# A change to a kernel

A Trainium2 kernel in Tile. Each change is traced through the code before it is run; then its result is given, and at the end why.

## The inputs

The reference program's inputs, by name, type and shape:

~~~text
x: float32 [32, 128, 128]
ctx_1024: float32 [32, 128, 128]
L0_xattn_Wq: float32 [128, 128]
L0_xattn_bq: float32 [128]
L0_xattn_Wk: float32 [128, 128]
L0_xattn_bk: float32 [128]
L0_xattn_Wv: float32 [128, 128]
L0_xattn_bv: float32 [128]
L0_xattn_Wo: float32 [128, 128]
L0_xattn_bo: float32 [128]
L0_ffn_conf_w: float32 [8, 128]
L0_ffn_conf_b: float32 [8]
L0_ffn_gate_w: float32 [8, 512, 128]
L0_ffn_up_w: float32 [8, 512, 128]
L0_ffn_down_w: float32 [8, 128, 512]
L0_ffn_wealth: float32 [8]
~~~

## The kernel

This version passes the check below. Lines that stand in the diff are not repeated here, as marked.

~~~python
from contextlib import ExitStack
import concourse.bass as bass
import concourse.tile as tile
from concourse import mybir
from concourse._compat import with_exitstack
from concourse.bass import ds
from concourse.masks import make_identity
F32 = mybir.dt.float32
FR = mybir.dt.float32r
BF = mybir.dt.bfloat16
I32 = mybir.dt.int32
AF = mybir.ActivationFunctionType
ALU = mybir.AluOpType
AX = mybir.AxisListType
PSUM = bass.MemoryType.PSUM
DRAM = bass.MemoryType.DRAM
NB, P, D = 32, 128, 128
# ... lines 18 to 38 stand in the diff
    wp = ctx.enter_context(tc.tile_pool(name="w", bufs=2))
    def bank():
# ... lines 41 to 123 stand in the diff
    V.tensor_scalar(cmean, cmean, 1.0 / D, None, ALU.mult)
    V.tensor_scalar(cwc, confw, cmean, None, ALU.subtract)
    ps = bank()
    PE.transpose(ps[:, :E], cwc, ident[:E, :E])
# ... lines 128 to 340 stand in the diff
                in_=rtg[g][:, i, :], in_offset=None)
# ... lines 342 to 516 stand in the diff
    f = "L0_ffn_"
    t = "L0_xattn_"
    rep = lambda v: A(np.broadcast_to(v, (P, v.shape[-1])))
    return dict(
        x=a["x"],
        ctxT=A(a["ctx_1024"].reshape(NB * P, D).T),
        wqkv=A(np.concatenate([a[t + "Wq"], a[t + "Wk"], a[t + "Wv"]], 1)),
        wo=a[t + "Wo"],
        woT=A(a[t + "Wo"].T),
        brow=rep(np.concatenate([a[t + "bk"], a[t + "bq"], a[t + "bv"]])),
        bo=A(a[t + "bo"].reshape(D, 1)),
        borow=rep(a[t + "bo"]),
# ... lines 529 to 536 stand in the diff
    import concourse.bacc as bacc
    from concourse.bass_utils import run_bass_kernel_spmd
    arrays = layout({k: np.asarray(v) for k, v in inputs.items()})
    nc = bacc.Bacc("TRN2", target_bir_lowering=False, num_devices=1)
    ins, args = {}, []
    for n, v in arrays.items():
        ins[f"in_{n}_dram"] = np.ascontiguousarray(v)
        args.append(nc.dram_tensor(f"in_{n}_dram", v.shape, mybir.dt.from_np(v.dtype), kind="ExternalInput").ap())
    out = nc.dram_tensor("out_0_dram", (NB * P + TT, D), F32, kind="ExternalOutput").ap()
    with tile.TileContext(nc) as tc:
        build(tc, *args, out)
    r = run_bass_kernel_spmd(nc, [ins], core_ids=[0])
    return r.results[0]["out_0_dram"][:NB * P].reshape(NB, P, D)
~~~

## The check

Each version is built for the chip and then run in the instruction-level simulator with its race detector on. The run must end, and the outputs must be finite and agree with the reference within bounds. A version can fail by a data race, a semaphore race, a deadlock, NaN or inf, wrong values, a read of memory that it has not written, or a refusal by the build. The simulator fills memory that was never written with NaN and refuses most reads of bytes that still belong to an earlier tile. Tile gives a tile its slot at its first write; tiles of one tag take their slots in the order in which the code first writes them, while other ready work may be reordered; a deadlock over slots is found when the kernel is built. The race detector takes semaphore waits and drains, with what follows from them, as order. Queue order serves between TensorE's matmuls and transposes, except in the row-tile case below; on another engine it does not order a compute instruction's write after an earlier compute instruction's read, whatever the distance. It also counts as data races, when nothing orders them, two engines on one PSUM bank and 32-partition quadrant, reads included; two matmuls from different row tiles of one tiling mode into one bank and quadrant; and two Pool instructions in which different Q7 cores both read or both write the same 16 partitions, the cores being counted from each operand's start partition. A wait on an engine's compute instruction covers its earlier compute instructions. Most reads of SBUF or PSUM bytes last written under another tensor's name are refused, padding included.

## Change 1, to the kernel above

~~~diff
--- before.py
+++ after.py
@@ -18,21 +18,39 @@
 H, DH = 16, 8
 E, FF = 8, 512
 NC = FF // P
-G = 4
-NG = NB // G
+E, FF = 8, 512
+NC = FF // P
+GS = [8, 8, 8, 8]
 TT = 256
 CAP = NB * P + TT
 PADROW = E * CAP
 RW = D + E + 1
 EPS = 1e-5
-WW = 4 * FF + NC * D
-FULL = [max(0, (g + 1) * G - 7) for g in range(NG - 1)]
+GU = 2 * FF
+WW = GU + NC * D
 NTILES = (2 * NB * P + E * (TT - 1)) // TT
+class Background:
+    def __init__(self):
+        self.q = []
+    def add(self, gen):
+        self.q.append(gen)
+    def step(self, n=1):
+        while n and self.q:
+            try:
+                next(self.q[0])
+                n -= 1
+            except StopIteration:
+                self.q.pop(0)
+    def drain(self):
+        while self.q:
+            self.step()
 @with_exitstack
-def build(ctx, tc, xn_d, ctxT_d, wqkv_d, wo_d, woT_d, brow_d, bo_d, borow_d, confw_d,
-          confb_d, wealth_d, gu_d, dw_d, out):
+def build(ctx, tc, x_d, ctxT_d, wqkv_d, wo_d, woT_d, brow_d, bo_d, borow_d, confw_d,
+          confb_d, wealth_d, w_d, out):
     nc = tc.nc
     V, S, GP, PE, SP = nc.vector, nc.scalar, nc.gpsimd, nc.tensor, nc.sync
+    ET = mybir.EngineType
+    ctx.enter_context(tc.manual_schedule(engines={ET.PE, ET.DVE, ET.Activation, ET.SP}))
     cp = ctx.enter_context(tc.tile_pool(name="c", bufs=1))
     dp = ctx.enter_context(tc.tile_pool(name="d", bufs=1, space=DRAM))
     pp = ctx.enter_context(tc.tile_pool(name="p", bufs=8, space=PSUM))
@@ -41,83 +59,117 @@
         return pp.tile([P, 512], F32, tag="ps", name="ps", bufs=8)
     def C(shape, dt, name):
         return cp.tile(shape, dt, name=name, tag=name)
+    def T(shape, name, bufs=2, dt=F32, tag=None):
+        return wp.tile(shape, dt, name=name, tag=tag or name, bufs=bufs)
     XS = dp.tile([PADROW + TT, RW], F32, name="XS")
-    x_all = C([P, NB, D], F32, "x_all")
-    for b0, b1 in ((0, 4), (4, 16), (16, 32)):
-        SP.dma_start(x_all[:, b0:b1, :], xn_d[b0:b1].rearrange("b p h -> p b h"))
-        if b0 == 0:
-            wqkv = C([P, 3 * D], F32, "wqkv")
-            SP.dma_start(wqkv, wqkv_d)
-            braw = C([P, 3 * D], F32, "braw")
-            SP.dma_start(braw, brow_d)
-            confw = C([E, D], F32, "confw")
-            SP.dma_start(confw, confw_d)
-            wo = C([P, D + E], F32, "wo")
-            SP.dma_start(wo[:, :D], wo_d)
-            woT = C([P, D], F32, "woT")
-            SP.dma_start(woT, woT_d)
-            bo = C([P, 1], F32, "bo")
-            SP.dma_start(bo, bo_d)
-            boraw = C([P, D + E], F32, "boraw")
-            SP.dma_start(boraw[:, :D], borow_d)
-            confb = C([P, E], F32, "confb")
-            SP.dma_start(confb, confb_d)
-            wealth = C([P, E], F32, "wealth")
-            SP.dma_start(wealth, wealth_d)
+    bg = Background()
+    xg, cg = {}, {}
+    def load_x(b0, b1):
+        t = C([P, b1 - b0, D], F32, f"x{b0}")
+        SP.dma_start(t, x_d[b0:b1].rearrange("b p h -> p b h"))
+        for b in range(b0, b1):
+            xg[b] = t[:, b - b0, :]
+    def load_c(b0, b1):
+        t = T([P, 4 * P], "cT", 3)
+        SP.dma_start(t[:, :(b1 - b0) * P], ctxT_d[:, b0 * P:b1 * P])
+        for b in range(b0, b1):
+            cg[b] = t[:, (b - b0) * P:(b - b0 + 1) * P]
+    def load(name, shape, src):
+        t = C(shape, F32, name)
+        SP.dma_start(t, src)
+        return t
+    load_x(0, 2)
+    wqkv = load("wqkv", [P, 3 * D], wqkv_d)
+    confw = load("confw", [E, D], confw_d)
+    braw = load("braw", [P, 3 * D], brow_d)
+    load_c(0, 2)
+    woT = load("woT", [P, D], woT_d)
+    wo = C([P, D + E], F32, "wo")
+    SP.dma_start(wo[:, :D], wo_d)
+    boraw = C([P, D + E], F32, "boraw")
+    SP.dma_start(boraw[:, :D], borow_d)
+    bo = load("bo", [P, 1], bo_d)
+    load_x(2, 8)
+    load_c(2, 4)
+    confb = load("confb", [P, E], confb_d)
+    wealth = load("wealth", [P, E], wealth_d)
     ident = C([P, P], F32, "ident")
     make_identity(nc, ident)
+    ones = C([P, P], BF, "ones")
+    GP.memset(ones, 1.0)
+    b3 = C([P, 3 * D], BF, "b3")
+    GP.memset(b3, 0.0)
+    brow = C([P, 3 * D + E], BF, "brow")
+    GP.memset(brow, 0.0)
+    GP.memset(brow[96:97, 0:256], 1.0)
+    neg1 = C([P, 1], F32, "neg1")
+    GP.memset(neg1, -1.0)
+    bo3 = C([P, D + E], BF, "bo3")
+    GP.memset(bo3, 0.0)
     tri = C([P, P], F32, "tri")
     GP.memset(tri, 1.0)
     GP.affine_select(out=tri, in_=tri, compare_op=ALU.is_ge, fill=0.0, base=0,
                      pattern=[[1, P]], channel_multiplier=-1)
-    stri = C([P, P], BF, "stri")
-    V.tensor_tensor(stri, tri, ident, ALU.subtract)
-    ones = C([P, P], BF, "ones")
-    GP.memset(ones, 1.0)
-    neg1 = C([P, 1], F32, "neg1")
-    GP.memset(neg1, -1.0)
     it_i = C([P, 64], I32, "it_i")
     GP.iota(it_i, pattern=[[1, 64]], base=0, channel_multiplier=0)
-    it = C([P, 64], F32, "it")
-    V.tensor_copy(it, it_i)
-    code = C([P, E], F32, "code")
-    V.tensor_scalar(code, it[:, :E], -1.0, float(E), ALU.mult, ALU.add)
-    ebase = C([P, E], F32, "ebase")
-    V.tensor_scalar(ebase, it[:, :E], float(CAP), None, ALU.mult)
-    thr = C([P, E, 16], F32, "thr")
-    V.tensor_scalar(thr, it[:, 0:16].unsqueeze(1).to_broadcast([P, E, 16]), float(TT), float(TT),
-                    ALU.mult, ALU.add)
-    thr0 = C([P, E, 16], F32, "thr0")
-    V.tensor_scalar(thr0, thr, float(TT), None, ALU.subtract)
     ids = C([P, NB], I32, "ids")
     GP.iota(ids, pattern=[[P, NB]], base=0, channel_multiplier=1)
-    pad = C([P, 2, RW], F32, "pad")
-    GP.memset(pad, 0.0)
-    pid = C([P, 2], I32, "pid")
-    GP.iota(pid, pattern=[[P, 2]], base=NB * P, channel_multiplier=1)
-    zr = C([P, 2, D], F32, "zr")
-    GP.memset(zr, 0.0)
-    SP.dma_start(out[NB * P:NB * P + TT, :].rearrange("(a p) h -> p a h", p=P), zr)
-    V.tensor_copy(pad[:, :, RW - 1:RW].bitcast(I32), pid.unsqueeze(2))
-    def split3(raw, n, name):
-        a0 = wp.tile([P, n], BF, name="a0", tag="ex")
-        r1 = wp.tile([P, n], F32, name="r1", tag="kv")
-        a1 = wp.tile([P, n], BF, name="a1", tag="vc", bufs=3)
-        f = C([P, n], BF, name)
-        V.tensor_copy(a0, raw)
-        V.tensor_tensor(r1, raw, a0, ALU.subtract)
-        V.tensor_copy(a1, r1)
-        GP.memset(f, 0.0)
-        V.tensor_copy(f[0:1, :], a0[0:1, :])
-        V.tensor_copy(f[32:33, :], a1[32:33, :])
-        V.tensor_tensor(f[64:65, :], r1[64:65, :], a1[64:65, :], ALU.subtract)
-        return f
-    brow = C([P, 3 * D + E], BF, "brow")
-    b3 = split3(braw, 3 * D, "b3")
-    GP.memset(brow, 0.0)
-    V.tensor_copy(brow[:, 0:256], b3[:, 0:256])
-    V.tensor_copy(brow[:, 264:392], b3[:, 256:384])
-    GP.memset(brow[96:97, 0:256], 1.0)
+    def rsqrt(y, a, v):
+        V.tensor_scalar(y.bitcast(I32), v.bitcast(I32), -0.5, 1597463007.0, ALU.mult, ALU.add)
+        yield
+        for _ in range(3):
+            V.tensor_tensor(a, y, y, ALU.mult)
+            yield
+            V.scalar_tensor_tensor(a, a, -0.5, v, ALU.mult, ALU.mult)
+            yield
+            V.scalar_tensor_tensor(y, a, 1.5, y, ALU.add, ALU.mult)
+            yield
+    ln1 = {}
+    def norm1(b0, b1, here):
+        n = b1 - b0
+        nm, m2, r, a = (T([P, n], k) for k in ("l1nm", "l1m2", "l1r", "l1a"))
+        if here:
+            for i in range(n):
+                bst = T([P, 6], "bst", 2)
+                mv = T([P, 2], "mv", 2)
+                V.bn_stats(bst, xg[b0 + i])
+                V.bn_aggr(mv, bst)
+                V.tensor_scalar(nm[:, i:i + 1], mv[:, 0:1], -1.0, None, ALU.mult)
+                V.tensor_scalar(m2[:, i:i + 1], mv[:, 1:2], EPS, None, ALU.add)
+        else:
+            for i in range(n):
+                S.activation(T([P, D], "junk", 2), xg[b0 + i], AF.Identity, accum_out=nm[:, i:i + 1])
+                yield
+            V.tensor_scalar(nm, nm, -1.0 / D, None, ALU.mult)
+            yield
+            for i in range(n):
+                S.activation(T([P, D], "junk", 2), xg[b0 + i], AF.Square, bias=nm[:, i:i + 1],
+                             accum_out=m2[:, i:i + 1])
+                yield
+            V.tensor_scalar(m2, m2, 1.0 / D, EPS, ALU.mult, ALU.add)
+            yield
+        yield from rsqrt(r, a, m2)
+        V.tensor_tensor(nm, nm, r, ALU.mult)
+        yield
+        V.tensor_tensor(m2, m2, r, ALU.mult)
+        yield
+        for i in range(n):
+            ln1[b0 + i] = (r[:, i:i + 1], nm[:, i:i + 1], m2[:, i:i + 1])
+    for _ in norm1(0, 2, True):
+        pass
+    def split3(f, raw, n):
+        a0 = T([P, 3 * D], "ex", 2, BF)
+        a1 = T([P, 3 * D], "kv", 2, BF)
+        r1 = T([P, 3 * D], "m")
+        V.tensor_copy(a0[:, :n], raw)
+        V.tensor_tensor(r1[:, :n], raw, a0[:, :n], ALU.subtract)
+        V.tensor_copy(a1[:, :n], r1[:, :n])
+        V.tensor_copy(f[0:1, :], a0[0:1, :n])
+        V.tensor_copy(f[32:33, :], a1[32:33, :n])
+        V.tensor_tensor(f[64:65, :], r1[64:65, :n], a1[64:65, :n], ALU.subtract)
+    split3(b3, braw, 3 * D)
+    V.tensor_copy(brow[0:96, 0:256], b3[0:96, 0:256])
+    V.tensor_copy(brow[0:96, 264:392], b3[0:96, 256:384])
     cmean = C([E, 1], F32, "cmean")
     V.tensor_reduce(cmean, confw, AX.X, ALU.add)
     cwc = C([E, D], F32, "cwc")
@@ -128,213 +180,266 @@
     wq = C([P, D + E], F32, "wq")
     V.tensor_copy(wq[:, D:], ps[:, :E])
     V.tensor_copy(wq[:, :D], wqkv[:, 0:D])
-    ps = bank()
-    PE.matmul(ps[:, :E], lhsT=woT, rhs=wq[:, D:], start=True, stop=True)
-    V.tensor_copy(wo[:, D:], ps[:, :E])
-    borep = C([P, P], F32, "borep")
-    V.tensor_copy(borep, bo.to_broadcast([P, P]))
-    ps = bank()
-    PE.matmul(ps[:, :E], lhsT=borep, rhs=wq[:, D:], start=True, stop=True)
-    V.tensor_copy(boraw[:, D:], ps[:, :E])
-    borow = split3(boraw, D + E, "bo3")
-    W = C([P, E * WW], F32, "W")
-    def prep(e):
-        raw = wp.tile([P, 2 * FF], F32, name="raw", tag="m")
-        SP.dma_start(raw, gu_d[:, e, :])
-        for i in range(2):
-            o = e * WW + 2 * FF * i
-            S.copy(W[:, o:o + FF].bitcast(FR), raw[:, FF * i:FF * i + FF])
-            GP.tensor_tensor(W[:, o + FF:o + 2 * FF].bitcast(FR), raw[:, FF * i:FF * i + FF],
-                             W[:, o:o + FF], ALU.subtract)
-        SP.dma_start(W[:, e * WW + 4 * FF:(e + 1) * WW], dw_d[:, e, :])
-    def rsqrt(v, n, tag):
-        y = wp.tile([P, n], F32, name="rs_y", tag=tag + "y", bufs=2)
-        a = wp.tile([P, n], F32, name="rs_a", tag=tag + "a", bufs=2)
-        V.tensor_scalar(y.bitcast(I32), v.bitcast(I32), -0.5, 1597463007.0, ALU.mult, ALU.add)
-        for _ in range(3):
-            V.tensor_tensor(a, y, y, ALU.mult)
-            V.scalar_tensor_tensor(a, a, -0.5, v, ALU.mult, ALU.mult)
-            V.scalar_tensor_tensor(y, a, 1.5, y, ALU.add, ALU.mult)
-        return y
-    def norm(src, n, tag, pool_bufs=2):
-        mv = wp.tile([P, n, 2], F32, name="mv", tag=tag + "mv", bufs=pool_bufs)
+    def late_setup():
+        ps = bank()
+        PE.matmul(ps[:, :E], lhsT=woT, rhs=wq[:, D:], start=True, stop=True)
+        V.tensor_copy(wo[:, D:], ps[:, :E])
+        borep = T([P, P], "ex")
+        V.tensor_copy(borep, bo.to_broadcast([P, P]))
+        ps = bank()
+        PE.matmul(ps[:, :E], lhsT=borep, rhs=wq[:, D:], start=True, stop=True)
+        V.tensor_copy(boraw[:, D:], ps[:, :E])
+        split3(bo3, boraw, D + E)
+    stri = C([P, P], BF, "stri")
+    it = C([P, 64], F32, "it")
+    code = C([P, E], F32, "code")
+    ebase = C([P, E], F32, "ebase")
+    thr = C([P, E, 16], F32, "thr")
+    thr0 = C([P, E, 16], F32, "thr0")
+    pad = C([P, 2, RW], F32, "pad")
+    pid = C([P, 2], I32, "pid")
+    zr = C([P, 2, D], F32, "zr")
+    base = [C([P, E], BF, "base0")]
+    done = C([P, E], F32, "done")
+    def later_setup():
+        GP.memset(pad, 0.0)
+        GP.iota(pid, pattern=[[P, 2]], base=NB * P, channel_multiplier=1)
+        GP.memset(zr, 0.0)
+        GP.memset(base[0], 0.0)
+        GP.memset(done, 0.0)
+        SP.dma_start(out[NB * P:NB * P + TT, :].rearrange("(a p) h -> p a h", p=P), zr)
+        V.tensor_tensor(stri, tri, ident, ALU.subtract)
+        yield
+        V.tensor_copy(it, it_i)
+        yield
+        V.tensor_scalar(code, it[:, :E], -1.0, float(E), ALU.mult, ALU.add)
+        yield
+        V.tensor_scalar(ebase, it[:, :E], float(CAP), None, ALU.mult)
+        yield
+        V.tensor_scalar(thr, it[:, 0:16].unsqueeze(1).to_broadcast([P, E, 16]), float(TT), float(TT),
+                        ALU.mult, ALU.add)
+        yield
+        V.tensor_scalar(thr0, thr, float(TT), None, ALU.subtract)
+        yield
+        V.tensor_copy(pad[:, :, RW - 1:RW].bitcast(I32), pid.unsqueeze(2))
+        pad_rows(XS[PADROW:PADROW + TT, :])
+        yield
+    st = {}
+    grp = {}
+    for g, n in enumerate(GS):
         for i in range(n):
-            st = wp.tile([P, 6], F32, name="st", tag="st", bufs=4)
-            V.bn_stats(st, src[:, i, :])
-            V.bn_aggr(mv[:, i, :], st)
-        ve = wp.tile([P, n], F32, name="ve", tag=tag + "ve", bufs=pool_bufs)
-        V.tensor_scalar(ve, mv[:, :, 1], EPS, None, ALU.add)
-        r = rsqrt(ve, n, tag)
-        nmr = wp.tile([P, n], F32, name="nmr", tag=tag + "nm", bufs=pool_bufs)
-        V.scalar_tensor_tensor(nmr, mv[:, :, 0], -1.0, r, ALU.mult, ALU.mult)
-        return r, nmr, ve
-    ln1 = {}
-    def ln1_of(b):
-        if b in ln1:
-            return ln1[b]
-        lo, hi = (0, 4) if b == 0 else (b, min(b + 4, NB))
-        r, nmr, ve = norm(x_all[:, lo:hi, :], hi - lo, "l1")
-        s = wp.tile([P, hi - lo], F32, name="s1", tag="l1s", bufs=2)
-        V.tensor_tensor(s, ve, r, ALU.mult)
-        for i in range(lo, hi):
-            ln1[i] = (r[:, i - lo:i - lo + 1], nmr[:, i - lo:i - lo + 1], s[:, i - lo:i - lo + 1])
-        return ln1[b]
-    st = {}
-    ctxT = {}
-    def stage_a(b):
-        if b % 4 == 0:
-            c = wp.tile([P, 4 * P], F32, name="cT", tag="cT", bufs=2)
-            SP.dma_start(c, ctxT_d[:, b * P:(b + 4) * P])
-            ctxT[b // 4] = c
-        r, nmr, s = ln1_of(b)
-        xn = wp.tile([P, D], F32, name="xn", tag="xn", bufs=2)
-        S.activation(xn, x_all[:, b, :], AF.Identity, bias=nmr, scale=r)
+            grp[sum(GS[:g]) + i] = (g, i)
+    x1g, lgg, ssg, m2g, rtg, posg, cnt = {}, {}, {}, {}, {}, {}, {}
+    def norm_x(b):
+        while b not in ln1:
+            bg.step()
+        r, nmr, _ = ln1[b]
+        xn = T([P, D], "xn")
+        S.activation(xn, xg[b], AF.Identity, bias=nmr, scale=r)
         ps = bank()
         PE.transpose(ps[:, :P], xn, ident)
-        xnT = wp.tile([P, P], F32, name="xnT", tag="xnT", bufs=2)
+        xnT = T([P, P], "xnT")
         S.copy(xnT, ps[:, :P])
+        st[b] = dict(xnT=xnT)
+    def qkv(b):
+        d = st[b]
         pa = bank()
+        c = cg[b]
         PE.matmul(pa[:, 0:392], lhsT=ones, rhs=brow, start=True, stop=False)
-        PE.matmul(pa[:, 128:264], lhsT=xnT, rhs=wq, start=False, stop=False)
-        c = ctxT[b // 4][:, (b % 4) * P:(b % 4 + 1) * P]
         PE.matmul(pa[:, 0:128], lhsT=c, rhs=wqkv[:, D:2 * D], start=False, stop=False)
-        PE.matmul(pa[:, 264:392], lhsT=c, rhs=wqkv[:, 2 * D:3 * D], start=False, stop=True)
-        ex = wp.tile([P, 256], F32, name="ex", tag="ex", bufs=2)
+        PE.matmul(pa[:, 264:392], lhsT=c, rhs=wqkv[:, 2 * D:3 * D], start=False, stop=False)
+        PE.matmul(pa[:, 128:264], lhsT=d["xnT"], rhs=wq, start=False, stop=True)
+        ex = T([P, 256], "ex")
         S.activation(ex, pa[:, 0:256], AF.Exp, bias=neg1)
-        vc = wp.tile([P, E + D], F32, name="vc", tag="vc", bufs=3)
+        vc = T([P, E + D], "vc", 4)
         S.copy(vc, pa[:, 256:392])
-        kq = wp.tile([P, 256], F32, name="kq", tag="kq", bufs=3)
+        kq = T([P, 256], "kq", 3)
         V.scalar_tensor_tensor(kq, ex, 1.0, pa[:, 0:256], ALU.min, ALU.max)
-        kv = wp.tile([P, H, DH, DH], F32, name="kv", tag="kv", bufs=2)
+        kv = T([P, DH, H, DH], "kv")
         GP.tensor_tensor(
-            kv, vc[:, E:].rearrange("p (h k) -> p h k", h=H).unsqueeze(3).to_broadcast([P, H, DH, DH]),
-            kq[:, 0:128].rearrange("p (h d) -> p h d", h=H).unsqueeze(2).to_broadcast([P, H, DH, DH]),
+            kv, vc[:, E:].rearrange("p (h k) -> p h k", h=H).unsqueeze(1).to_broadcast([P, DH, H, DH]),
+            kq[:, 0:128].rearrange("p (h d) -> p d h", h=H).unsqueeze(3).to_broadcast([P, DH, H, DH]),
             ALU.mult)
-        st[b] = dict(vc=vc, kq=kq, kv=kv, s=s)
-    def stage_b(b):
+        d.update(vc=vc, kq=kq, kv=kv)
+    def zsum(b):
         d = st[b]
-        kv = d["kv"].rearrange("p h k d -> p (h k d)")
-        kq = d["kq"]
-        m = wp.tile([P, H * DH, DH], F32, name="m", tag="m", bufs=2)
-        for i in range(2):
-            ps = bank()
-            PE.matmul(ps, lhsT=tri, rhs=kv[:, 512 * i:512 * i + 512], start=True, stop=True)
-            h0 = i * H // 2
-            V.tensor_tensor(
-                m[:, 64 * i:64 * i + 64, :].rearrange("p (h k) d -> p h k d", k=DH),
-                ps.rearrange("p (h k d) -> p h k d", k=DH, d=DH),
-                kq[:, 128 + 64 * i:128 + 64 * i + 64].rearrange("p (h d) -> p h d", d=DH).unsqueeze(2)
-                .to_broadcast([P, H // 2, DH, DH]), ALU.mult)
         pz = bank()
-        PE.matmul(pz[:, :P], lhsT=tri, rhs=kq[:, 128:256], start=True, stop=True)
-        rz = wp.tile([P, P], F32, name="rz", tag="rz", bufs=2)
-        V.reciprocal(rz, pz[:, :P])
-        res = wp.tile([P, P], F32, name="res", tag="res", bufs=2)
-        V.tensor_reduce(res, m, AX.X, ALU.add)
-        o = wp.tile([P, P], F32, name="o", tag="o", bufs=2)
-        V.tensor_tensor(o, res, rz, ALU.mult)
-        d["o"] = o
-    x1g, lgg, rtg = {}, {}, {}
-    def stage_c(b):
-        d = st.pop(b)
-        g, i = divmod(b, G)
+        PE.matmul(pz[:, :P], lhsT=d["kq"][:, 128:256], rhs=tri, start=True, stop=True)
+        y0 = T([P, P], "y0")
+        S.activation(y0, pz[:, :P], AF.Ln)
+        S.activation(y0, y0, AF.Exp, scale=-1.0)
+        d.update(pz=pz, y0=y0)
+    def zfix(b):
+        d = st[b]
+        a = T([P, P], "za")
+        V.scalar_tensor_tensor(a, d["pz"][:, :P], -1.0, d["y0"], ALU.mult, ALU.mult)
+        d.update(za=a)
+    def sums(b, i):
+        d = st[b]
+        kv = d["kv"].rearrange("p d h k -> p (d h k)")
         if i == 0:
-            x1g[g] = wp.tile([P, G, D], F32, name="x1", tag="x1", bufs=2)
-            lgg[g] = wp.tile([P, G, E], F32, name="lg", tag="lg", bufs=2)
+            d["m"] = T([P, DH, H, DH], "m")
+        m = d["m"]
         ps = bank()
-        PE.transpose(ps[:, :P], d["o"], ident)
-        oT = wp.tile([P, P], F32, name="oT", tag="oT", bufs=2)
-        S.copy(oT, ps[:, :P])
+        PE.matmul(ps, lhsT=tri, rhs=kv[:, 512 * i:512 * i + 512], start=True, stop=True)
+        q = d["kq"][:, 128:256].rearrange("p (h d) -> p d h", d=DH)[:, 4 * i:4 * i + 4, :]
+        V.tensor_tensor(m[:, 4 * i:4 * i + 4], ps.rearrange("p (d h k) -> p d h k", h=H, k=DH),
+                        q.unsqueeze(3).to_broadcast([P, 4, H, DH]), ALU.mult)
+    def half(b):
+        m = st[b]["m"]
+        V.tensor_tensor(m[:, 0:4], m[:, 0:4], m[:, 4:8], ALU.add)
+    def resT(b):
+        d = st[b]
+        m = d["m"].rearrange("p d h k -> p d (h k)")
+        ps = bank()
+        for i in range(4):
+            PE.matmul(ps[:, :P], lhsT=m[:, i, :], rhs=ident, start=(i == 0), stop=(i == 3))
+        t = T([P, P], "rt0")
+        V.tensor_tensor(t, ps[:, :P], d["y0"], ALU.mult)
+        oT = T([P, P], "oT")
+        V.scalar_tensor_tensor(oT, d["za"], 2.0, t, ALU.add, ALU.mult)
+        d["oT"] = oT
+    def proj(b):
+        d = st[b]
+        g, i = grp[b]
+        if i == 0:
+            x1g[g] = T([P, GS[g], D], "x1")
+            lgg[g] = T([P, GS[g], E], "lg")
+            ssg[g] = T([P, GS[g]], "ss")
+            m2g[g] = T([P, GS[g]], "m2")
         pw = bank()
-        PE.matmul(pw[:, :D + E], lhsT=ones, rhs=borow, start=True, stop=False)
-        PE.matmul(pw[:, :D + E], lhsT=oT, rhs=wo, start=False, stop=True)
-        V.tensor_tensor(x1g[g][:, i, :], pw[:, :D], x_all[:, b, :], ALU.add)
-        V.scalar_tensor_tensor(lgg[g][:, i, :], d["vc"][:, :E], d["s"], pw[:, D:D + E], ALU.mult, ALU.add)
-    base = {0: C([P, E], BF, "base0")}
-    GP.memset(base[0], 0.0)
-    done = C([P, E], F32, "done")
-    GP.memset(done, 0.0)
-    cnt = {}
+        PE.matmul(pw[:, :D + E], lhsT=ones, rhs=bo3, start=True, stop=False)
+        PE.matmul(pw[:, :D + E], lhsT=d["oT"], rhs=wo, start=False, stop=True)
+        V.scalar_tensor_tensor(x1g[g][:, i, :], pw[:, :D], 1.0, xg[b], ALU.mult, ALU.add,
+                               accum_out=ssg[g][:, i:i + 1])
+        V.tensor_scalar(ssg[g][:, i:i + 1], ssg[g][:, i:i + 1], -1.0 / D, None, ALU.mult)
+        V.scalar_tensor_tensor(lgg[g][:, i, :], d["vc"][:, :E], ln1[b][2], pw[:, D:D + E], ALU.mult, ALU.add)
+        S.activation(T([P, D], "junk", 2), x1g[g][:, i, :], AF.Square, bias=ssg[g][:, i:i + 1],
+                     accum_out=m2g[g][:, i:i + 1])
+        st.pop(b)
     def bc(ap, n):
         return ap.unsqueeze(2).to_broadcast([P, n, E])
     def eb(ap, n):
         return ap.unsqueeze(1).to_broadcast([P, n, E])
-    def out_write(g):
-        q = SP.dma_start(out[g * G * P:(g + 1) * G * P, :].rearrange("(b p) h -> p b h", p=P), x1g[g])
+    def route(g):
+        G = GS[g]
+        b0 = sum(GS[:g])
+        x1, lg, nm, m2 = x1g.pop(g), lgg.pop(g), ssg.pop(g), m2g.pop(g)
+        q = SP.dma_start(out[b0 * P:(b0 + G) * P, :].rearrange("(b p) h -> p b h", p=P), x1)
         tc.declare_no_dep(q.ins, group="add", reason="other tokens")
-    posg = {}
-    def route(g):
-        out_write(g)
-        x1 = x1g.pop(g)
-        lg = lgg.pop(g)
-        r, nmr, _ = norm(x1, G, "l2")
-        rt = wp.tile([P, G, RW], F32, name="rt", tag="rt", bufs=2)
-        for i in range(G):
-            S.activation(rt[:, i, 0:D], x1[:, i, :], AF.Identity, bias=nmr[:, i:i + 1], scale=r[:, i:i + 1])
-        GP.tensor_copy(rt[:, :, RW - 1:RW].bitcast(I32), ids[:, g * G:(g + 1) * G].unsqueeze(2))
+        r, a = T([P, G], "l2r"), T([P, G], "l2a")
+        V.tensor_scalar(m2, m2, 1.0 / D, EPS, ALU.mult, ALU.add)
+        yield
+        yield from rsqrt(r, a, m2)
+        V.tensor_tensor(nm, nm, r, ALU.mult)
+        yield
+        rt = T([P, G, RW], "rt")
+        GP.tensor_copy(rt[:, :, RW - 1:RW].bitcast(I32), ids[:, b0:b0 + G].unsqueeze(2))
         def t3(name, dt=F32):
-            return wp.tile([P, G, E], dt, name=name, tag="r_" + name, bufs=2)
+            return T([P, G, E], name, 2, dt, "r_" + name)
         def t2(name, dt=F32):
-            return wp.tile([P, G], dt, name=name, tag="r_" + name, bufs=2)
+            return T([P, G], name, 2, dt, "r_" + name)
         bid = t3("bid")
         V.tensor_tensor(bid, lg, bc(r, G), ALU.mult)
+        yield
         V.tensor_tensor(bid, bid, eb(confb, G), ALU.add)
+        yield
         S.activation(bid, bid, AF.Exp, scale=-1.0)
+        yield
+        hs = list(range(G))
+        def h1():
+            if hs:
+                i = hs.pop(0)
+                S.activation(rt[:, i, 0:D], x1[:, i, :], AF.Identity, bias=nm[:, i:i + 1], scale=r[:, i:i + 1])
+        h1()
         V.tensor_scalar(bid, bid, 1.0, None, ALU.add)
+        yield
         V.reciprocal(bid, bid)
+        yield
         V.tensor_tensor(bid, bid, eb(wealth, G), ALU.mult)
+        yield
         sel, top = [], []
         for k in range(2):
             m = t2(f"m{k}")
             V.tensor_reduce(m, bid, AX.X, ALU.max)
+            yield
+            h1()
             c = t3("cd")
             V.tensor_tensor(c, bid, bc(m, G), ALU.is_equal)
+            yield
+            h1()
             V.tensor_tensor(c, c, eb(code, G), ALU.mult)
+            yield
             mx = t2("mx")
             V.tensor_reduce(mx, c, AX.X, ALU.max)
+            yield
+            h1()
             s = t3(f"s{k}")
             V.tensor_tensor(s, c, bc(mx, G), ALU.is_equal)
+            yield
             sel.append(s)
             top.append(m)
             if k == 0:
                 V.scalar_tensor_tensor(bid, s, -1e30, bid, ALU.mult, ALU.add)
+                yield
+            h1()
         w1, w2 = t2("w1"), t2("w2")
         V.tensor_tensor(w2, top[1], top[0], ALU.subtract)
+        yield
         S.activation(w2, w2, AF.Exp)
-        V.tensor_scalar(w1, w2, 1.0, None, ALU.add)
-        V.reciprocal(w1, w1)
-        V.tensor_tensor(w2, w2, w1, ALU.mult)
-        u1, u2 = t3("u1"), t3("u2")
-        V.tensor_tensor(u1, sel[0], bc(w1, G), ALU.mult)
-        V.tensor_tensor(u2, sel[1], bc(w2, G), ALU.mult)
-        V.tensor_tensor(rt[:, :, D:D + E], u1, u2, ALU.add)
+        yield
+        while hs:
+            h1()
+            yield
         sb = t3("sb", BF)
         V.tensor_tensor(sb, sel[0], sel[1], ALU.add)
-        cum = wp.tile([P, G + 1, E], BF, name="cum", tag="r_cum", bufs=2)
+        yield
+        cum = T([P, G + 1, E], "cum", 2, BF)
         V.tensor_copy(cum[:, 0, :], base[g])
+        yield
         for i in range(G):
             V.tensor_tensor(cum[:, i + 1, :], cum[:, i, :], sb[:, i, :], ALU.add)
-        base[g + 1] = cum[:, G, :]
+            yield
+        base.append(cum[:, G, :])
         ps = bank()
         PE.matmul(ps[:, 0:G * E], lhsT=stri, rhs=sb.rearrange("p g e -> p (g e)"), start=True, stop=False)
         PE.matmul(ps[:, 0:G * E], lhsT=ones, rhs=cum[:, 0:G, :].rearrange("p g e -> p (g e)"),
                   start=False, stop=True)
         PE.matmul(ps[:, G * E:G * E + E], lhsT=ones, rhs=cum[:, G, :], start=True, stop=True)
+        V.tensor_scalar(w1, w2, 1.0, None, ALU.add)
+        yield
+        V.reciprocal(w1, w1)
+        yield
         pos = t3("pos")
         V.tensor_tensor(pos, ps[:, 0:G * E].rearrange("p (g e) -> p g e", e=E), eb(ebase, G), ALU.add)
-        posi = wp.tile([P, 2, G], I32, name="posi", tag="r_posi", bufs=2)
-        for k in range(2):
-            pf = t2(f"pf{k}")
-            t = t3("tp")
-            V.tensor_tensor(t, pos, sel[k], ALU.mult)
-            V.tensor_reduce(pf, t, AX.X, ALU.add)
-            V.tensor_copy(posi[:, k, :], pf)
-        n = wp.tile([P, E], F32, name="cnt", tag="r_cnt", bufs=2)
+        yield
+        n = T([P, E], "cnt", 2)
         V.tensor_copy(n, ps[:, G * E:G * E + E])
-        cnt[g] = n
-        rtg[g] = rt
-        posg[g] = posi
-    def scatter(g, i):
+        yield
+        V.tensor_tensor(w2, w2, w1, ALU.mult)
+        yield
+        u1, u2, p1, p2 = t3("u1"), t3("u2"), t3("p1"), t3("p2")
+        V.tensor_tensor(p1, pos, sel[0], ALU.mult)
+        yield
+        V.tensor_tensor(p2, pos, sel[1], ALU.mult)
+        yield
+        V.tensor_tensor(u1, sel[0], bc(w1, G), ALU.mult)
+        yield
+        V.tensor_tensor(u2, sel[1], bc(w2, G), ALU.mult)
+        yield
+        pf = T([P, 2, G], "pf")
+        posi = T([P, 2, G], "posi", 2, I32)
+        V.tensor_reduce(pf[:, 0, :], p1, AX.X, ALU.add)
+        yield
+        V.tensor_reduce(pf[:, 1, :], p2, AX.X, ALU.add)
+        yield
+        V.tensor_tensor(rt[:, :, D:D + E], u1, u2, ALU.add)
+        yield
+        V.tensor_copy(posi, pf)
+        yield
+        cnt[g], rtg[g], posg[g] = n, rt, posi
+    def scatter(b):
+        g, i = grp[b]
         for k in range(2):
             q = GP.indirect_dma_start(
                 out=XS[:, :], out_offset=bass.IndirectOffsetOnAxis(ap=posg[g][:, k, i:i + 1], axis=0),
@@ -342,175 +447,252 @@
             tc.declare_no_dep(q.ins, group="xs", reason="every row is written once")
             tc.declare_no_dep(q.ins, group="ld", reason="rows of later tiles")
             tc.add_to_no_dep_group("xs", q.ins)
-    def assign(g, T, last):
+    def pad_rows(dst):
+        q = SP.dma_start(dst.rearrange("(a p) r -> p a r", p=P), pad)
+        tc.declare_no_dep(q.ins, group="xs", reason="rows behind an expert's last")
+        tc.declare_no_dep(q.ins, group="ld", reason="rows behind an expert's last")
+        tc.add_to_no_dep_group("xs", q.ins)
+    plan = {}
+    def assign(g, N, last):
         n = cnt[g]
         def t1(name, w=E, dt=F32):
-            return wp.tile([P, w], dt, name=name, tag="a_" + name, bufs=2)
-        cmp_ = wp.tile([P, E, 16], F32, name="cmp", tag="a_cmp", bufs=1)
+            return T([P, w], name, 1, dt, "a_" + name)
+        if last:
+            rp = t1("rp")
+            V.tensor_tensor(rp, n, ebase, ALU.add)
+            yield
+            rpi = t1("rpi", E, I32)
+            V.tensor_copy(rpi, rp)
+            yield
+            for e in range(E):
+                rv = SP.value_load(rpi[0:1, e:e + 1], min_val=0, max_val=PADROW)
+                pad_rows(XS[ds(rv, TT), :])
+        cmp_ = T([P, E, 16], "cmp", 1)
         V.tensor_tensor(cmp_, n.unsqueeze(2).to_broadcast([P, E, 16]), thr0 if last else thr,
                         ALU.is_gt if last else ALU.is_ge)
+        yield
         av = t1("av")
         V.tensor_reduce(av, cmp_, AX.X, ALU.add)
+        yield
         V.tensor_tensor(av, av, done, ALU.subtract)
-        cum = t1("cumi")
-        V.tensor_copy(cum, av)
+        yield
+        cum = av
         for sh in (1, 2, 4):
             c2 = t1(f"cum{sh}")
+            V.tensor_tensor(c2[:, sh:], cum[:, sh:], cum[:, :E - sh], ALU.add)
             V.tensor_copy(c2[:, :sh], cum[:, :sh])
-            V.tensor_tensor(c2[:, sh:], cum[:, sh:], cum[:, :E - sh], ALU.add)
+            yield
             cum = c2
-        oh = wp.tile([P, T, E], F32, name="oh", tag="a_oh", bufs=2)
-        le = wp.tile([P, T, E], F32, name="le", tag="a_le", bufs=1)
-        V.tensor_tensor(le, eb(cum, T), bc(it[:, :T], T), ALU.is_le)
+        oh = T([P, N, E], f"oh{g}", 1)
+        le = T([P, N, E], f"le{g}", 1)
+        V.tensor_tensor(le, eb(cum, N), bc(it[:, :N], N), ALU.is_le)
+        yield
+        bse = t1("bse")
+        V.tensor_tensor(bse, done, av, ALU.add)
+        yield
         V.tensor_scalar(oh[:, :, 0:1], le[:, :, 0:1], -1.0, 1.0, ALU.mult, ALU.add)
         V.tensor_tensor(oh[:, :, 1:], le[:, :, :E - 1], le[:, :, 1:], ALU.subtract)
-        e_f = t1("ef", T)
+        yield
+        V.tensor_tensor(bse, bse, cum, ALU.subtract)
+        yield
+        e_f = t1("ef", N)
         V.tensor_reduce(e_f, le, AX.X, ALU.add)
-        bse = t1("bse")
-        V.tensor_tensor(bse, done, av, ALU.add)
-        V.tensor_tensor(bse, bse, cum, ALU.subtract)
+        yield
         V.scalar_tensor_tensor(bse, bse, float(TT), ebase, ALU.mult, ALU.add)
-        V.tensor_tensor(le, oh, eb(bse, T), ALU.mult)
-        row = t1("row", T)
+        yield
+        V.tensor_tensor(le, oh, eb(bse, N), ALU.mult)
+        yield
+        row = t1("row", N)
         V.tensor_reduce(row, le, AX.X, ALU.add)
-        V.scalar_tensor_tensor(row, it[:, :T], float(TT), row, ALU.mult, ALU.add)
-        reg = wp.tile([P, 2, T], I32, name="reg", tag="a_reg", bufs=2)
+        yield
+        V.scalar_tensor_tensor(row, it[:, :N], float(TT), row, ALU.mult, ALU.add)
+        yield
+        reg = T([P, 2, N], f"reg{g}", 1, I32)
         if last:
-            inv = t1("inv", T)
+            inv = t1("inv", N)
             V.tensor_scalar(inv, e_f, float(E), float(PADROW), ALU.is_equal, ALU.mult)
+            yield
             V.tensor_tensor(row, row, inv, ALU.add)
+            yield
             V.tensor_scalar(row, row, float(PADROW), None, ALU.min)
             V.tensor_scalar(e_f, e_f, float(E - 1), None, ALU.min)
+            yield
         else:
             al = t1("al")
             V.tensor_reduce(al, oh.rearrange("p t e -> p e t"), AX.X, ALU.add)
+            yield
             V.tensor_tensor(done, done, al, ALU.add)
+            yield
+        V.tensor_scalar(reg[:, 1, :], e_f, float(WW), None, ALU.mult)
         V.tensor_copy(reg[:, 0, :], row)
-        V.tensor_scalar(reg[:, 1, :], e_f, float(WW), None, ALU.mult)
-        if last:
-            rp = t1("rp")
-            V.tensor_tensor(rp, n, ebase, ALU.add)
-            rpi = wp.tile([P, E], I32, name="rpi", tag="a_rpi", bufs=1)
-            V.tensor_copy(rpi, rp)
-            for e in range(E + 1):
-                if e < E:
-                    rv = SP.value_load(rpi[0:1, e:e + 1], min_val=0, max_val=PADROW)
-                    dst = XS[ds(rv, TT), :]
-                else:
-                    dst = XS[PADROW:PADROW + TT, :]
-                q = SP.dma_start(dst.rearrange("(a p) r -> p a r", p=P), pad)
-                tc.declare_no_dep(q.ins, group="xs", reason="rows behind an expert's last")
-                tc.declare_no_dep(q.ins, group="ld", reason="rows behind an expert's last")
-                tc.add_to_no_dep_group("xs", q.ins)
-        return reg, oh
-    def load(reg, i):
+        yield
+        plan[g] = (reg, oh)
+    tiles = {}
+    def t_load(t, reg, oh, i):
         rv = SP.value_load(reg[0:1, 0, i:i + 1], min_val=0, max_val=PADROW)
         ev = SP.value_load(reg[0:1, 1, i:i + 1], min_val=0, max_val=(E - 1) * WW)
-        xs = wp.tile([P, 2, RW], F32, name="xs", tag="xs", bufs=3)
+        wt = T([P, WW], "wt", 3)
+        SP.dma_start(wt, w_d[:, ds(ev, WW)])
+        xs = T([P, 2, RW], "xs", 4)
         q = SP.dma_start(xs, XS[ds(rv, TT), :].rearrange("(a p) r -> p a r", p=P))
         tc.add_to_no_dep_group("ld", q.ins)
-        wt = wp.tile([P, WW], F32, name="wt", tag="wt", bufs=2)
-        SP.dma_start(wt, W[:, ds(ev, WW)])
-        return xs, wt
-    NAD = [0]
-    def tile_steps(reg, oh, i, silu):
-        z = {}
-        def s_load():
-            z["xs"], z["wt"] = load(reg, i)
-        def s_in():
-            xs = z["xs"]
-            ps = bank()
-            for a in range(2):
-                PE.transpose(ps[:, a * P:(a + 1) * P], xs[:, a, 0:D], ident)
-            xh = wp.tile([P, TT], FR, name="xh", tag="xh", bufs=2)
-            xl = wp.tile([P, TT], FR, name="xl", tag="xl", bufs=2)
-            S.copy(xh, ps[:, :TT])
-            V.tensor_tensor(xl, ps[:, :TT], xh.bitcast(F32), ALU.subtract)
-            z["xh"], z["xl"] = xh, xl
-            wm = wp.tile([P, 2, E], F32, name="wm", tag="wm", bufs=2)
-            w = wp.tile([P, 2], F32, name="wsel", tag="wsel", bufs=2)
-            V.tensor_tensor(wm, xs[:, :, D:D + E], oh[:, i, :].unsqueeze(1).to_broadcast([P, 2, E]), ALU.mult)
-            V.tensor_reduce(w, wm, AX.X, ALU.add)
-            z["w"] = w
-            z["hT"] = wp.tile([P, NC, TT], F32, name="hT", tag="hT", bufs=2)
-        def s_gu(c):
-            wt, xh, xl = z["wt"], z["xh"], z["xl"]
-            ps = bank()
-            for j in range(2):
-                o = ps[:, j * TT:(j + 1) * TT]
-                hi = wt[:, 2 * FF * j + P * c:2 * FF * j + P * c + P].bitcast(FR)
-                lo = wt[:, 2 * FF * j + FF + P * c:2 * FF * j + FF + P * c + P].bitcast(FR)
-                PE.matmul(o, lhsT=hi, rhs=xh, start=True, stop=False)
-                PE.matmul(o, lhsT=hi, rhs=xl, start=False, stop=False)
-                PE.matmul(o, lhsT=lo, rhs=xh, start=False, stop=True)
-            sg = wp.tile([P, TT], F32, name="sg", tag="sg", bufs=3)
-            if silu:
-                S.activation(sg, ps[:, 0:TT], AF.Silu)
-            else:
-                S.activation(sg, ps[:, 0:TT], AF.Tanh, scale=0.5)
-                V.scalar_tensor_tensor(sg, sg, 1.0, ps[:, 0:TT], ALU.add, ALU.mult)
-            V.tensor_tensor(z["hT"][:, c, :], sg, ps[:, TT:2 * TT], ALU.mult)
-        def s_down(c):
-            if c == 0:
-                z["py"] = bank()
-            for a in range(2):
-                PE.matmul(z["py"][:, a * P:(a + 1) * P], lhsT=z["hT"][:, c, a * P:(a + 1) * P],
-                          rhs=z["wt"][:, 4 * FF + c * D:4 * FF + (c + 1) * D],
-                          start=(c == 0 and a == 0), stop=(c == NC - 1), skip_group_check=True)
-        def s_out():
-            y = wp.tile([P, 2, D], F32, name="y", tag="y", bufs=3)
-            for a in range(2):
-                if silu:
-                    S.activation(y[:, a, :], z["py"][:, a * P:(a + 1) * P], AF.Copy, scale=z["w"][:, a:a + 1])
-                else:
-                    V.tensor_scalar(y[:, a, :], z["py"][:, a * P:(a + 1) * P], z["w"][:, a:a + 1], 0.5,
-                                    ALU.mult, ALU.mult)
-            NAD[0] += 1
-            for a in range(2):
-                q = GP.indirect_dma_start(
-                    out=out, out_offset=bass.IndirectOffsetOnAxis(
-                        ap=z["xs"][:, a, RW - 1:RW].bitcast(I32), axis=0),
-                    in_=y[:, a, :], in_offset=None, compute_op=ALU.add)
-                tc.declare_no_dep(q.ins, group=f"add{NAD[0]}", reason="other tokens")
-                tc.add_to_no_dep_group(f"add{NAD[0]}", q.ins)
-                tc.add_to_no_dep_group("add", q.ins)
-        return s_load, s_in, s_gu, s_down, s_out
-    for e in range(E):
-        prep(e)
-    for b in range(NB + 2):
-        if b < NB:
-            stage_a(b)
-        if 0 <= b - 1 < NB:
-            stage_b(b - 1)
-        if 0 <= b - 2 < NB:
-            stage_c(b - 2)
-            if (b - 2) % G == G - 1:
-                g = (b - 2) // G
-                route(g)
-                for i in range(G):
-                    scatter(g, i)
-    reg, oh = assign(NG - 1, NTILES, True)
-    tl = [tile_steps(reg, oh, i, True) for i in range(NTILES)]
-    tl[0][0]()
-    tl[0][1]()
+        tiles[t] = dict(wt=wt, xs=xs, oh=oh[:, i, :])
+    def t_in(t):
+        z = tiles[t]
+        xs, wt = z["xs"], z["wt"]
+        ps = bank()
+        for a in range(2):
+            PE.transpose(ps[:, a * P:(a + 1) * P], xs[:, a, 0:D], ident)
+        xh, xl = T([P, TT], "xh", 2, FR), T([P, TT], "xl", 2, FR)
+        S.copy(xh, ps[:, :TT])
+        V.tensor_tensor(xl, ps[:, :TT], xh.bitcast(F32), ALU.subtract)
+        z.update(xh=xh, xl=xl, wh=T([P, GU], "wh", 2, FR), wl=T([P, GU], "wl", 2, FR),
+                 hT=T([P, NC, TT], "hT"))
+    def t_split(t, i):
+        z = tiles[t]
+        o = slice(512 * i, 512 * i + 512)
+        S.copy(z["wh"][:, o], z["wt"][:, o])
+        V.tensor_tensor(z["wl"][:, o], z["wt"][:, o], z["wh"][:, o].bitcast(F32), ALU.subtract)
+    def t_weight(t):
+        z = tiles[t]
+        wm, w = T([P, 2, E], "wm"), T([P, 2], "wsel", 3)
+        V.tensor_tensor(wm, z["xs"][:, :, D:D + E], z["oh"].unsqueeze(1).to_broadcast([P, 2, E]), ALU.mult)
+        V.tensor_reduce(w, wm, AX.X, ALU.add)
+        z["w"] = w
+    def t_gu(t, c):
+        z = tiles[t]
+        ps = bank()
+        for j in range(2):
+            o = ps[:, j * TT:(j + 1) * TT]
+            s = slice(256 * c + P * j, 256 * c + P * j + P)
+            PE.matmul(o, lhsT=z["wh"][:, s], rhs=z["xh"], start=True, stop=False)
+            PE.matmul(o, lhsT=z["wh"][:, s], rhs=z["xl"], start=False, stop=False)
+            PE.matmul(o, lhsT=z["wl"][:, s], rhs=z["xh"], start=False, stop=True)
+        sg = T([P, TT], "sg", 3)
+        S.activation(sg, ps[:, 0:TT], AF.Silu)
+        V.tensor_tensor(z["hT"][:, c, :], sg, ps[:, TT:2 * TT], ALU.mult)
+    def t_down(t, c):
+        z = tiles[t]
+        if c == 0:
+            z["py"] = bank()
+        for a in range(2):
+            PE.matmul(z["py"][:, a * P:(a + 1) * P], lhsT=z["hT"][:, c, a * P:(a + 1) * P],
+                      rhs=z["wt"][:, GU + c * D:GU + (c + 1) * D],
+                      start=(c == 0 and a == 0), stop=(c == NC - 1), skip_group_check=True)
+    def t_out(t):
+        z = tiles.pop(t)
+        y = T([P, 2, D], "y", 3)
+        for a in range(2):
+            S.activation(y[:, a, :], z["py"][:, a * P:(a + 1) * P], AF.Copy, scale=z["w"][:, a:a + 1])
+        for a in range(2):
+            q = GP.indirect_dma_start(
+                out=out, out_offset=bass.IndirectOffsetOnAxis(ap=z["xs"][:, a, RW - 1:RW].bitcast(I32), axis=0),
+                in_=y[:, a, :], in_offset=None, compute_op=ALU.add)
+            tc.declare_no_dep(q.ins, group=f"add{t}", reason="other tokens")
+            tc.add_to_no_dep_group(f"add{t}", q.ins)
+            tc.add_to_no_dep_group("add", q.ins)
+    load_c(4, 8)
+    load_x(8, 16)
+    L1 = [(2, 8), (8, 16), (16, 24), (24, 32)]
+    ready = []
+    norm_x(0)
+    NS1 = NTILES and (sum(GS[:-1]) - 7)
+    for m in range(NB + 2):
+        if m == 0:
+            for _ in norm1(2, 8, True):
+                pass
+            bg.add(later_setup())
+        if m < NB:
+            qkv(m)
+        if m == 0:
+            late_setup()
+        bg.step(2)
+        if 0 <= m - 2:
+            resT(m - 2)
+        bg.step(1)
+        if 0 <= m - 1 < NB:
+            sums(m - 1, 0)
+            bg.step(2)
+            sums(m - 1, 1)
+            bg.step(2)
+            half(m - 1)
+        if m < NB:
+            zsum(m)
+        bg.step(2)
+        if m + 1 < NB:
+            norm_x(m + 1)
+        if 0 <= m - 2:
+            proj(m - 2)
+            g, i = grp[m - 2]
+            if i == GS[g] - 1:
+                bg.add(route(g))
+                def then(g=g):
+                    ready.extend(b for b in grp if grp[b][0] == g)
+                    if g == len(GS) - 2:
+                        yield from assign(g, NS1, False)
+                    yield
+                bg.add(then())
+        bg.step(1)
+        if m < NB:
+            zfix(m)
+        if m in (1, 4, 17):
+            b0 = {1: 8, 4: 16, 17: 24}[m]
+            bg.add(norm1(b0, b0 + 8, False))
+            if b0 + 16 <= NB:
+                load_x(b0 + 8, b0 + 16)
+        if m % 4 == 1 and m + 7 + 4 <= NB:
+            load_c(m + 7, m + 11)
+        if ready:
+            scatter(ready.pop(0))
+    g1, g2 = len(GS) - 2, len(GS) - 1
+    def tail():
+        while ready:
+            scatter(ready.pop(0))
+            yield
+        yield from assign(g2, NTILES - NS1, True)
+    bg.add(tail())
+    while g1 not in plan:
+        bg.step()
+    def ld(t):
+        if t >= NTILES:
+            return
+        g, i = (g1, t) if t < NS1 else (g2, t - NS1)
+        while g not in plan:
+            bg.step()
+        t_load(t, *plan[g], i)
+    ld(0)
+    ld(1)
+    t_in(0)
+    t_split(0, 0)
+    t_split(0, 1)
+    t_weight(0)
     for t in range(NTILES):
-        s_load, s_in, s_gu, s_down, s_out = tl[t]
-        if t + 1 < NTILES:
-            tl[t + 1][0]()
-        s_gu(0)
+        ld(t + 2)
+        n = t + 1 < NTILES
+        t_gu(t, 0)
+        bg.step(4)
         if t > 0:
-            tl[t - 1][3](3)
-            tl[t - 1][4]()
-        s_gu(1)
-        s_down(0)
-        s_gu(2)
-        s_down(1)
-        if t + 1 < NTILES:
-            tl[t + 1][1]()
-        s_gu(3)
-        s_down(2)
-    tl[-1][3](3)
-    tl[-1][4]()
+            t_down(t - 1, 3)
+            t_out(t - 1)
+        if n:
+            t_split(t + 1, 0) if t + 1 in tiles and "wh" in tiles[t + 1] else None
+        t_gu(t, 1)
+        bg.step(4)
+        t_down(t, 0)
+        if n:
+            t_in(t + 1)
+            t_split(t + 1, 0)
+        t_gu(t, 2)
+        bg.step(4)
+        t_down(t, 1)
+        if n:
+            t_split(t + 1, 1)
+            t_weight(t + 1)
+        t_gu(t, 3)
+        bg.step(4)
+        t_down(t, 2)
+    t_down(NTILES - 1, 3)
+    t_out(NTILES - 1)
 def layout(a):
     import numpy as np
     A = np.ascontiguousarray
@@ -529,8 +711,11 @@
         confw=a[f + "conf_w"],
         confb=rep(a[f + "conf_b"]),
         wealth=rep(a[f + "wealth"]),
-        gu=A(np.concatenate([a[f + "gate_w"], a[f + "up_w"]], 1).transpose(2, 0, 1)),
-        dw=A(a[f + "down_w"].transpose(0, 2, 1).reshape(E, NC, P, D).transpose(2, 0, 1, 3).reshape(P, E, NC * D)),
+        w=A(np.concatenate([
+            np.stack([a[f + "gate_w"].reshape(E, NC, P, D), a[f + "up_w"].reshape(E, NC, P, D)], 2)
+            .transpose(4, 0, 1, 2, 3).reshape(D, E, GU),
+            a[f + "down_w"].transpose(0, 2, 1).reshape(E, NC, P, D).transpose(2, 0, 1, 3).reshape(P, E, NC * D),
+        ], 2).reshape(P, E * WW)),
     )
 def kernel(**inputs):
     import numpy as np
~~~

### Trace

1. The hunks in the diff's order.
 - Header: `GS = [8, 8, 8, 8]`, `GU`, `WW`; a `Background` generator queue; `manual_schedule` on PE, DVE, Activation and SP.
 - Loads and constants: per-slice `x0`, `x2`, `x8`... tiles, `cT` with 3 slots, memsets moved to Pool.
 - `norm1`/`rsqrt`: generators over tags `l1nm`, `l1m2`, `l1r`, `l1a`, 2 slots each.
 - Stage functions: `norm_x`, `qkv`, `zsum`, `zfix`, `sums`, `half`, `resT`, `proj`; PSUM tag `ps`, 8 banks.
 - `route`, `scatter`, `pad_rows`, `assign`: generators; DRAM `XS`, no-dep groups `xs` and `ld`.
 - Tile steps: `wt` now comes from DRAM and is split on chip into `wh` and `wl`.
 - Main loop: a hand-made interleave with `bg.step`; `layout` packs `w`.

2. Setup reads. `b3`, `brow` and `bo3` are zeroed by Pool before `split3` writes rows 0, 32 and 64. `brow[96:97, 0:256]` is 1.0, and `V.tensor_copy(brow[0:96, 0:256], b3[0:96, 0:256])` leaves that row alone. `wo[:, D:]` and `boraw[:, D:]` are written in `late_setup`, and `bo3` is first read by `proj(0)` at m=2. `pad_rows` is defined before the loop first steps `later_setup`. Each is written before it is read.

3. PSUM in `qkv`. The `brow` matmul has `start=True` over columns 0 to 391, and the other three accumulate onto subsets. 392 fp32 is 1568 bytes, inside one bank. In `resT` four matmuls of `m[:, i, :]` against `ident` sum pairs of d after `half`, giving the transposed sum. `zsum` computes the transposed denominator, so the layouts agree.

4. `zfix`: a = -z·y0, then oT = (2 - z·y0)·t with t = res·y0, one Newton step on the reciprocal. The signs hold.

5. Slots of the `norm1` tags. `T([P, n], k) for k in ("l1nm", "l1m2", "l1r", "l1a")` takes the default `bufs=2`. The calls come as (0,2), (2,8), (8,16), (16,24), (24,32). `l1m2` of call 3 therefore takes the slot of call 1, and call 4 that of call 2. When is call 1's `l1m2` last read? `ln1[b0 + i]` holds `m2[:, i:i + 1]` as item 2, and `proj` reads it: `V.scalar_tensor_tensor(lgg[g][:, i, :], d["vc"][:, :E], ln1[b][2], ...)`. Block 1's read is in `proj(1)`, called with m - 2 = 1, so at m=3. Blocks 2 to 7 end with `proj(7)` at m=9.

6. When is call 3's `l1m2` first written? `later_setup` yields 7 times. m=0 gives 2+1+2+1 = 6 steps, and m=1 takes the seventh and then finds the queue empty. At the end of m=1, `bg.add(norm1(8, 16, False))`. At m=2 the steps are 2+1+2+2+2 = 9 before `proj(0)` and 1 after it. Yields 1 to 8 are the Identity activations and yield 9 is the `nm` scaling. The tenth step is the first `S.activation(..., AF.Square, bias=nm[:, i:i + 1], accum_out=m2[:, i:i + 1])`. So the first write of the third `l1m2` tile stands on ScalarE at the end of m=2.

7. Can that write go ahead? Both slots are held by calls 1 and 2. The older is free only after the VectorE read in `proj(1)`, which stands in m=3 and so later in the code. What precedes `proj(1)` on VectorE in m=3? `qkv(3)` has `V.scalar_tensor_tensor(kq, ex, 1.0, pa[:, 0:256], ALU.min, ALU.max)`, which needs `S.activation(ex, pa[:, 0:256], AF.Exp, bias=neg1)` of the same block. That activation follows the Square on ScalarE.

8. Is the order on these engines really fixed? `tc.manual_schedule(engines={ET.PE, ET.DVE, ET.Activation, ET.SP})` names both. Its body is not printed; read plainly, those engines run in code order. The Trainium skill's ScalarE and VectorE queues are strict FIFO as well, so once emitted in that order neither engine can pass a waiting instruction. The cycle is: ScalarE Square(8) waits for the slot; the slot waits for VectorE `proj(1)`; that stands behind VectorE `kq(3)`; `kq(3)` waits for ScalarE Exp(3); Exp(3) stands behind Square(8). Nothing in it depends on timing.

9. Could the first slot be free otherwise? `l1nm` of call 1 is last read by `norm_x(1)` at m=0, so call 3's `nm` writes pass. Only `m2` outlives its use there, through `lgg`. Call 4 repeats the pattern more widely: added at m=4, it writes `m2` at the tenth step of m=5, while call 2's `m2` is needed until `proj(7)` at m=9.

10. Remaining places: the scatters. `route` has 54 yields at G=8. Route(2) is added at m=25 and `ready` grows at the fourth step of m=31. Pops at m=31, 32 and 33 scatter blocks 16 to 18; blocks 19 to 23 wait in `ready` for `tail()`, behind `route(3)`. `while g1 not in plan` exits at once, because `assign(2, ...)` ended at m=33.

11. So `ld(0)` to `ld(5)` are traced before blocks 19 to 23 are scattered, since 16 steps per tile reach the scatters only at t=3. `scatter` declares `tc.declare_no_dep(q.ins, group="ld", reason="rows of later tiles")`, so nothing orders these loads with those writes. `cnt[2]` counts all of group 2, so some loaded tiles may include such rows. That is a race or an unwritten read depending on routing data, met only when the kernel runs.

12. Space: `wt` 3×6 KiB, `wh` and `wl` 16 KiB, `x` 16 KiB, `kv` and `m` 16 KiB, with other tags after them; below the limit. NS1 is 24 - 7 = 17 and NTILES is 39, both consistent with the counts.

13. Weighing. The `l1m2` cycle of steps 5 to 8 holds on every schedule with ScalarE and VectorE in code order, and slot deadlocks show at build, before any data moves. The unscattered rows of step 11 come second, since they need a run and particular routing. The forecast is a deadlock found at build.

Verdict before the run: it deadlocks (chance of passing: 4 in 100).

### Result

The version deadlocked.

~~~text
DeadlockException: Deadlock detected!
Tile rt_2072 (needed by I-2073, InstTensorCopy from kernel.py::337) is waiting for a slot of tag 'rt' (without tag= or offset=, a tile's tag is its name) of pool 'w' (bufs=2); all of that tag's slots are held by rt_1468, rt_936.
Tile l1m2_349 (needed by I-410, InstActivation from kernel.py::146) is waiting for a slot of tag 'l1m2' (without tag= or offset=, a tile's tag is its name) of pool 'w' (bufs=2); all of that tag's slots are held by l1m2_119, l1m2_189.
If the tiles on a line above must be live at the same time, raise bufs= for their tag or give some of them another tag.
  line 731, in kernel: with tile.TileContext(nc) as tc:
~~~

## Trying a fix

Steps 5 to 9: `l1m2_349`, I-410, waits on `l1m2_119` and `l1m2_189`; the `rt` line follows. Call 4's `l1nm` has the same fault, against `norm_x(7)`. Five calls need five slots. Also mended: step 11's late scatters.

~~~diff
--- before.py
+++ after.py
@@ -102,5 +102,5 @@
     brow = C([P, 3 * D + E], BF, "brow")
     GP.memset(brow, 0.0)
-    GP.memset(brow[96:97, 0:256], 1.0)
+    V.memset(brow[96:97, 0:256], 1.0)
     neg1 = C([P, 1], F32, "neg1")
     GP.memset(neg1, -1.0)
@@ -128,5 +128,5 @@
     def norm1(b0, b1, here):
         n = b1 - b0
-        nm, m2, r, a = (T([P, n], k) for k in ("l1nm", "l1m2", "l1r", "l1a"))
+        nm, m2, r, a = (T([P, n], k, 5) for k in ("l1nm", "l1m2", "l1r", "l1a"))
         if here:
             for i in range(n):
@@ -654,4 +654,6 @@
     while g1 not in plan:
         bg.step()
+    while ready:
+        scatter(ready.pop(0))
     def ld(t):
         if t >= NTILES:
~~~

Each `norm1` call gets its own slots, so no statistic waits for a later reader; the added space is under 1 KiB per partition. The other tags appear to free in code order, `rt` included. Blocks 19 to 23 are scattered before `ld(0)`, whose load then depends on them. The `brow` row moves to VectorE, behind a wait on Pool. What remains is a race or a wrong value that the deadlock hid. Chance of passing: 72 in 100.

The patched version passed the check.

The run confirms that the patched version passes; it was not run on a chip. Five slots cure the deadlock, but "Five calls need five slots" is too strong: in the printed order three would do for `l1m2` and `l1nm`, and `l1r` and `l1a` could keep two. These smaller counts were not run. Neither the scatters ahead of `ld(0)` nor `V.memset` were run alone, so no run proves the need for either. By the check's rules, two Pool memsets of row 96 by different cores, with no wait between them, are a data race; here both write one tile, `brow`, and Tile orders such writes.

## Why change 1 failed

Slots of one tag are given in code order at the first write, as the check's rules say; that engines keep code order rests on `manual_schedule`, whose body is not printed. Before the change, `ln1_of` made new tiles only when `stage_a` reached a group of four: the third group's first write stood at b=8, after `stage_c(3)` at b=5, so two slots sufficed. For the scatters, a load of `XS` traced before a scatter gets no wait for the rows which that scatter writes.

On a chip. The build stops while the instructions are being ordered, so no program exists and nothing reaches a chip.

The trace in hindsight. Step 1 is wrong in two asides: `scatter` and `pad_rows` are plain functions, not generators, and the memsets were already on Pool before the change, which only moves their place in the code. Steps 5 to 8 decided the verdict and hold. Step 8 rested on code order under `manual_schedule`, whose body is not printed; the message agrees with it. Step 9 rightly frees `l1nm` for call 3 but does not look at `l1nm` of call 4. The `rt` line was not foreseen.

The hazard of step 11, loads traced ahead of the scatters of blocks 19 to 23, is removed in the patched version. No message named it, and the deadlock came first, so what the check would have said of it is not shown here.

To carry over. When a kernel's engines are kept in code order and a tile's slices are stored for later stages, set the last read of the oldest slot against the first write of the tile that reuses it. If all slots of the tag are held, and the last read of every one of them stands behind that write on its engine or waits, directly or through others, for an instruction that does, the slots deadlock. A write that only waits for a read on another engine, where that read needs nothing behind the write, does not.
